# A change to a kernel

A Trainium2 kernel in raw Bass. Each change is traced through the code before it is run; then its result is given, and at the end why.

## The kernel

This version passes the check below. Parts that the changes do not touch are left out, as marked.

~~~python
import concourse.bass as bass
from concourse import mybir
from contextlib import ExitStack
F32 = mybir.dt.float32
FP16 = mybir.dt.float16
I32 = mybir.dt.int32
U32 = mybir.dt.uint32
ALU = mybir.AluOpType
ACT = mybir.ActivationFunctionType
AX = mybir.AxisListType
ds = bass.ds
def graph_layer_kernel(nc, x, src, dst, W0, b0, W1, b1, W2, b2, Wf, bf, Wqkv, Wout, gamma,
                       U_i, V_i, b_i, U_f, V_f, b_f, U_c, V_c, b_c, U_o, V_o, b_o, out):
    P = nc.NUM_PARTITIONS
    N, D = x.shape
    E = src.shape[0]
    KH = D // P
    NT = -(-N // P)
    NP = NT * P
    LAST = N - (NT - 1) * P
    HEADS, DH = 8, 32
    SCALE = DH ** -0.5
    EPS = 1e-5
    LAYERS = 3
    G, GR = 4, 32
    UG, SU = 6, 3
    BG = UG * SU
    NG = BG * (-(-N // (BG * G)))
    NU = NG // UG
    ND = NG * G
    US = NT * G
    ET = -(-E // P)
    EL = E - (ET - 1) * P
    ER = (E - P) // GR + 2
    EB = -(-ER // P)
    NGP = -(-NG // 64) * 64
    HG = NGP // 2
    CW = 512
    CHUNKS = [(c, min(CW, ND - c)) for c in range(0, ND, CW)]
    CH, L, UN = 32, 80, 8
    USED = -(-N // L)
    WARM = 3
    SKIP = UN
    COARSE = 7 * UN
    TOL = 2.0 ** -15
    TC = 4
    GW = KH * CH
    assert CH * L == NP and (NT - 2) % 3 == 0
    y_dram = nc.dram_tensor("y_dram", (NP, 2 * D), FP16, kind="Internal").ap()
    ctx = ExitStack()
    with ctx:
        def sb(name, shape, dt):
            return ctx.enter_context(nc.sbuf_tensor(name, shape, dt))
        def sem(name):
            return ctx.enter_context(nc.semaphore(name))
        ps = [ctx.enter_context(nc.psum_tensor(f"bank{i}", [P, 512], F32)) for i in range(8)]
        X = sb("X", [P, NT, D], F32)
        hT = sb("hT", [P, KH, NP], F32)
        AT = sb("AT", [P, NT, ND], FP16)
        Yp = sb("Yp", [P, NT, 2, D], FP16)
        rz = sb("rz", [P, ND + ND // 2], F32)
        inv = rz[:, 0:ND]
# ... lines 63 to 65 left out
        tmp = sb("tmp", [P, KH, CW], F32)
        ident = sb("ident", [P, P], F32)
        ones_h = sb("ones_h", [P, P], FP16)
        ones_f = sb("ones_f", [P, P], F32)
# ... lines 70 to 75 left out
        flag = sb("flag", [1, 4], I32)
# ... lines 77 to 79 left out
        gen_iota = sb("gen_iota", [P, CW], I32)
        gen_src = sb("gen_src", [P, 1], U32)
        gen_dst = sb("gen_dst", [P, 1], I32)
        gen_col = sb("gen_col", [P, 1], F32)
        norms = sb("norms", [P, 3], F32)
        bound = sb("bound", [P, 3], F32)
        scale = sb("scale", [P, LAYERS, 2], I32)
        scale_f = scale[:, :, :].bitcast(F32)
        expo = sb("expo", [P, 1], I32)
        degree = sb("degree", [1, 4, 8], F32)
        at32 = AT[:, :, :].rearrange("p a b -> p (a b)").bitcast(F32)
        yp32 = Yp[:, :, :, :].rearrange("p a b c -> p (a b c)").bitcast(F32)
        cut = [0]
        def early(n):
            cut[0] += n
            return at32[:, cut[0] - n:cut[0]]
        wqkv = early(KH * 3 * D).rearrange("p (k n) -> p k n", k=KH)
        wout = early(KH * D).rearrange("p (k n) -> p k n", k=KH)
        gam = early(D)
# ... lines 99 to 117 left out
        def build(n32):
            cut2[0] += n32
            assert cut2[0] <= ND + ND // 2
            return rz[:, cut2[0] - n32:cut2[0]]
        onehot_u = build(2 * BG * US // 2).bitcast(FP16).rearrange("p (b g n) -> p b g n", b=2, g=BG)
        onehot_a = build(2 * BG * P // 2).bitcast(FP16).rearrange("p (b g n) -> p b g n", b=2, g=BG)
# ... lines 124 to 130 left out
        inside = sb("inside", [P, NGP], FP16)
# ... lines 132 to 165 left out
        h_hi = st[:, 12 * GW:13 * GW].bitcast(FP16).rearrange("p (b n) -> p b n", b=2)
        h_lo = st[:, 13 * GW:14 * GW].bitcast(FP16).rearrange("p (b n) -> p b n", b=2)
        names = """x_last_loaded wmix_loaded mixvec_loaded edges_loaded bias_loaded
        const_ready iota_ready x_bn x_stat var_done std_done rstd_done xn_ready xt_done xt_copied
        kv_done k_copied kmax_done kmaxb_ready kshift_done kexp_done v_copied v_ones ctx_done
        ctx_den ctx_norm ctx_tr ctx_trc ctxw_done ctxw_copied
        q_done qmax_done qsub_done qexp_done qsum_done qrec_done qn_done qt_done qt_copied
        att_done att_copied att_bn att_stats att_std att_rstd att_n att_added bf_added
        raw_set dve_step first_ready less_done starts_sum start_lo start_ready row_hot edge_fields fields_done
        inside_ready pair_ready hot_ready counts_done counts_stored
        cnt_done inv_a inv_done some_done
        wd_done y_done y_hi y_lo cat_added agg_done u_done t1_done t2_done t3_done h_done
        mean2_done norm_ready norm_sum scale_ready
        std2_done rstd2_done x2_bn x2_stat xn2_ready xt2_done xt2_copied
        u_loaded v_loaded gb_loaded g_done g_stored g_wrap v_hi v_lo st_init
        cg_done ci_done co_done gg_done gi_done go_done hc_done c_done tc_done hhi_done h_f32
        hlo_done end_diff end_total end_max end_tr end_flag shift_c noted
        gen_cols gen_hots gen_used y_stored gen_iota_ready graph_flag
        scan_done ht_done y_added out_stored warm_done""".split()
        S = {n: sem(n) for n in names}
# ... lines 186 to 191 left out
        XT = -(-(NT - 1) // (LAYERS + 1))
        ST, FT = 8, 12
        block = ctx.enter_context(nc.Block())
        def col(t):
            return slice(t * P, (t + 1) * P)
        NC = len(CHUNKS)
        def degree_bank(c):
            return ps[(4 + c) % 8]
        def edge_tiles(eng, body):
            body(0, P, True, False)
            with eng.Fori(1, ET - 1) as t:
                body(t, P, False, False)
            body(ET - 1, EL, False, True)
# ... lines 205 to 228 left out
        TW = TC * L
        def gate_input_order(transpose, gates):
            t = 0
            for s in range(-1, NP // TW):
                while t < min(NT, -(-(s + 2) * TW // P)):
                    transpose(t)
                    t += 1
                if s >= 0:
                    gates(s)
# ... lines 238 to 340 left out
                def body(t, rows, first, last):
                    n = p * ET + t
                    pool.wait_ge(S["gen_used"], n + 1)
                    if rows == P:
                        s_, d_ = src[ds(t * P, P)], dst[ds(t * P, P)]
                    else:
                        s_, d_ = src[(ET - 1) * P:E], dst[(ET - 1) * P:E]
                    pool.dma_start(gen_src[0:rows, :], s_.bitcast(U32).rearrange("(p o) -> p o", o=1)) \
                        .then_inc(S["gen_edges", p // NC], 16)
                    pool.dma_start(gen_dst[0:rows, :], d_.rearrange("(p o) -> p o", o=1)) \
                        .then_inc(S["gen_edges", p // NC], 16)
                    if gather:
                        pool.wait_ge(S["gen_edges", p // NC], (t + (p % NC * ET + 1)) * 32)
                        pool.sem_inc(S["noted"], 1)
                        nc.gpsimd.indirect_dma_start(
                            out=gen_rows[0:rows, :], out_offset=None, in_=y_dram[:, :],
                            in_offset=bass.IndirectOffsetOnAxis(ap=gen_src[0:rows, 0:1], axis=0)) \
                            .then_inc(S["gen_gathered", p // NC], 16)
# ... lines 359 to 374 left out
            def transposed_copies(done, copied, dest):
                for t in range(NT):
                    act.wait_ge(S[done], t + 1)
                    nc.scalar.copy(dest[:, :, col(t)], ps[t % 2][:, 0:D].rearrange("p (k n) -> p k n", k=KH)) \
                        .then_inc(S[copied], 1)
# ... lines 380 to 414 left out
            def first_parts(l):
                act.wait_ge(S["scale_ready"], l + 1)
                for t in range(NT):
                    n = l * NT + t
                    act.wait_ge(S["y_done"], n + 1)
                    nc.scalar.activation(Yp[:, t, 0, :], ps[t % 2][:, 0:D], ACT.Identity,
                                         scale=scale_f[:, l, 0:1]).then_inc(S["y_hi"], 1)
# ... lines 422 to 440 left out
            def copy_transposed(t):
                act.wait_ge(S["xt2_done"], t + 1)
                nc.scalar.copy(hT[:, :, col(t)], ps[4 + t % 2][:, 0:D].rearrange("p (k n) -> p k n", k=KH)) \
                    .then_inc(S["xt2_copied"], 1)
            def store_gates(s):
                for b in range(3 * KH):
                    n = s * 3 * KH + b
                    act.wait_ge(S["g_done"], n + 1)
                    dest = xg[:, 0:L, b * CH + TC * s:b * CH + TC * s + TC].rearrange("p t c -> p c t")
                    nc.scalar.activation(dest, ps[n % 4][:, 0:TW].rearrange("p (c t) -> p c t", c=TC),
                                         ACT.Identity, bias=gcol[:, b // KH, b % KH:b % KH + 1]) \
                        .then_inc(S["g_stored"], 1)
# ... lines 453 to 472 left out
        def _(dve):
# ... lines 474 to 477 left out
            nc.vector.memset(v1[:, :, :, P:P + 1], 1.0).then_inc(S["v_ones"], 1)
            def norm_stats(data, ready, done, stats):
                for t in range(NT):
                    ready(t)
                    if t >= 2:
                        dve.wait_ge(S[stats], t - 1)
                    nc.vector.bn_stats(bn6[:, t % 2, :], data[:, t, :]).then_inc(S[done], 1)
                    dve.wait_ge(S[done], t + 1)
                    nc.vector.bn_aggr(stat[:, t, :], bn6[:, t % 2, :]).then_inc(S[stats], 1)
                dve.wait_ge(S[stats], NT)
            def x_ready(t):
                if t % XT == 0 and t < NT - 1:
                    dve.wait_ge(S["x_loaded", t // XT], 16)
                if t == NT - 1:
                    dve.wait_ge(S["x_last_loaded"], 16)
            norm_stats(X, x_ready, "x_bn", "x_stat")
            nc.vector.tensor_scalar(mean[:, :], stat[:, :, 1], EPS, None, ALU.add).then_inc(S["var_done"], 1)
            dve.wait_ge(S["std_done"], 1)
            nc.vector.reciprocal(rstd[:, :], rstd[:, :]).then_inc(S["rstd_done"], 1)
            dve.wait_ge(S["rstd_done"], 1)
            for t in range(NT):
                if t >= 2:
                    dve.wait_ge(S["xt_done"], t - 1)
                nc.vector.tensor_scalar(xn[:, t % 2], X[:, t, :], stat[:, t, 0:1], rstd[:, t:t + 1],
                                        ALU.subtract, ALU.mult).then_inc(S["xn_ready"], 1)
            done = [0]
            log_p, log_g = P.bit_length() - 1, G.bit_length() - 1
            def step(ins):
                done[0] += 1
                ins.then_inc(S["dve_step"], 1)
                dve.wait_ge(S["dve_step"], done[0])
            def rows_below():
                dve.wait_ge(S["edges_loaded"], 96)
                nc.vector.tensor_copy(first[:, :], draw[:, :, 0]).then_inc(S["first_ready"], 1)
                dve.wait_ge(S["first_ready"], 1)
                dve.wait_ge(S["iota_ready"], 12)
                for b in range(EB):
                    nc.vector.tensor_scalar(less[:, b, :], begin[:, :], first[:, b:b + 1], None, ALU.is_gt) \
                        .then_inc(S["less_done"], 1)
            def source_fields():
                nc.vector.tensor_scalar(f_i, sraw, log_p, log_g, ALU.arith_shift_right, ALU.arith_shift_left) \
                    .then_inc(S["edge_fields"], 1)
                nc.vector.tensor_scalar(f_j, draw, G - 1, None, ALU.bitwise_and).then_inc(S["edge_fields"], 1)
                dve.wait_ge(S["edge_fields"], 2)
                nc.vector.tensor_tensor(f_i, f_i, f_j, ALU.bitwise_or).then_inc(S["edge_fields"], 1)
                dve.wait_ge(S["edge_fields"], 3)
                nc.vector.tensor_copy(edge_u, f_i).then_inc(S["edge_fields"], 1)
            def other_fields():
                nc.vector.tensor_scalar(sraw, sraw, P - 1, None, ALU.bitwise_and).then_inc(S["edge_fields"], 1)
                nc.vector.tensor_scalar(draw, draw, log_g, None, ALU.arith_shift_right).then_inc(S["edge_fields"], 1)
                dve.wait_ge(S["edge_fields"], 6)
                nc.vector.tensor_copy(edge_a, sraw).then_inc(S["edge_fields"], 1)
                nc.vector.tensor_copy(edge_g, draw).then_inc(S["edge_fields"], 1)
            def start_rows():
                dve.wait_ge(S["starts_sum"], 1)
                for h in range(2):
                    nc.vector.tensor_scalar(start[:, h * HG:(h + 1) * HG], ps[h][:, 0:HG], -1.0, 0.0,
                                            ALU.add, ALU.max).then_inc(S["start_ready"], 1)
                dve.wait_ge(S["start_ready"], 2)
                for b in range(EB):
                    nc.vector.tensor_scalar(less[:, b, :], start[:, :], row_no[:, b:b + 1], None, ALU.is_equal) \
                        .then_inc(S["row_hot"], 1)
            def window_pairs():
                dve.wait_ge(S["fields_done"], 3)
                for h in range(2):
                    g_ = slice(h * HG, (h + 1) * HG)
                    nc.vector.tensor_tensor(inside[:, g_], ps[6 + h][:, 0:HG], group[:, g_], ALU.is_equal) \
                        .then_inc(S["inside_ready"], 1)
                for h in range(2):
                    g_ = slice(h * HG, (h + 1) * HG)
                    nc.vector.tensor_copy(pair_u[:, g_, :], ps[h][:, 0:HG].unsqueeze(2).to_broadcast([P, HG, 2])) \
                        .then_inc(S["pair_ready"], 1)
                dve.wait_ge(S["inside_ready"], 2)
                for h in range(2):
                    g_ = slice(h * HG, (h + 1) * HG)
                    nc.vector.scalar_tensor_tensor(out=pair_a[:, g_, :],
                                                   in0=ps[4 + h][:, 0:HG].unsqueeze(2).to_broadcast([P, HG, 2]),
                                                   scalar=1.0,
                                                   in1=inside[:, g_].unsqueeze(2).to_broadcast([P, HG, 2]),
                                                   op0=ALU.add, op1=ALU.mult).then_inc(S["pair_ready"], 1)
            def weight_norms(l):
                dve.wait_ge(S["wd_loaded", l], 16)
                dve.wait_ge(S["wcat_loaded", l], 16)
                lower, d_ = Wcat[:, l % 2, :, 0:D], Wd[:, l % 2]
                nc.vector.tensor_tensor(d_, d_, lower, ALU.subtract).then_inc(S["wd_done"], 1)
                dve.wait_ge(S["wd_done"], l + 1)
                square = tmp[:, 0, 0:KH * D] if l == 0 else squares
                sq = square.rearrange("p (k n) -> p k n", k=KH)
                for i, w_ in enumerate((d_, lower)):
                    step(nc.vector.tensor_tensor(sq, w_, w_, ALU.mult))
                    step(nc.vector.tensor_reduce(norms[:, i:i + 1], sq, AX.XY, ALU.add))
                step(nc.vector.tensor_tensor(square[:, 0:KH], bcol[:, l, :], bcol[:, l, :], ALU.mult))
                nc.vector.tensor_reduce(norms[:, 2:3], square[:, 0:KH], AX.X, ALU.add) \
                    .then_inc(S["norm_ready"], 1)
            def set_scale(l):
                dve.wait_ge(S["norm_sum"], l + 1)
                total = ps[1][:, 0:3]
                step(nc.vector.tensor_tensor(bound[:, 1:2], bound[:, 0:1], total[:, 1:2], ALU.mult))
                step(nc.vector.tensor_scalar(expo[:, :], bound[:, 1:2].bitcast(I32), 23, None,
                                             ALU.arith_shift_right))
                step(nc.vector.tensor_scalar(expo[:, :], expo[:, :], -125.0, None, ALU.add))
                step(nc.vector.tensor_scalar(expo[:, :], expo[:, :], 1, None, ALU.arith_shift_right))
                step(nc.vector.tensor_scalar(expo[:, :], expo[:, :], -1.0, 15.0 + 127.0, ALU.mult, ALU.add))
                step(nc.vector.tensor_scalar(expo[:, :], expo[:, :], 127.0, None, ALU.min))
                step(nc.vector.tensor_scalar(scale[:, l, 0:1], expo[:, :], 23, None, ALU.arith_shift_left))
                step(nc.vector.tensor_scalar(expo[:, :], expo[:, :], -1.0, 254.0, ALU.mult, ALU.add))
                step(nc.vector.tensor_scalar(scale[:, l, 1:2], expo[:, :], 23, None, ALU.arith_shift_left))
                step(nc.vector.tensor_copy(norms[:, :], total))
                step(nc.vector.tensor_tensor(bound[:, 1:2], norms[:, 0:1], norms[:, 1:2], ALU.add))
                step(nc.vector.tensor_tensor(bound[:, 1:2], bound[:, 1:2], bound[:, 0:1], ALU.mult))
                step(nc.vector.tensor_scalar(bound[:, 1:2], bound[:, 1:2], 2.0, None, ALU.mult))
                step(nc.vector.tensor_tensor(bound[:, 0:1], bound[:, 1:2], norms[:, 2:3], ALU.add))
                step(nc.vector.tensor_scalar(bound[:, 0:1], bound[:, 0:1], 2.0, None, ALU.mult))
                nc.vector.tensor_scalar(bound[:, 0:1], bound[:, 0:1], 1.0, None, ALU.mult) \
                    .then_inc(S["scale_ready"], 1)
# ... lines 593 to 603 left out
                    other_fields()
                if t == ST + 2:
                    start_rows()
                if t == FT + 4:
                    window_pairs()
            dve.wait_ge(S["bias_loaded"], 48)
            step(nc.vector.memset(bound[:, :], float(D)))
            weight_norms(0)
            set_scale(0)
            dve.wait_ge(S["kmaxb_ready"], 1)
            for t in range(NT):
                rows = LAST if t == NT - 1 else P
                if t >= 2:
                    dve.wait_ge(S["kexp_done"], t - 1)
                nc.vector.tensor_tensor(kshift[0:rows, t % 2], kraw[0:rows, t, :], kmaxb[0:rows],
                                        ALU.subtract).then_inc(S["kshift_done"], 1)
            dve.wait_ge(S["ctx_done"], NT)
            dve.wait_ge(S["iota_ready"], 5)
            for k in range(KH):
                nc.vector.reciprocal(den[:, 2 * k:2 * k + 1], ps[2 + k][:, P:P + 1]).then_inc(S["ctx_den"], 1)
                dve.wait_ge(S["ctx_den"], 2 * k + 1)
                nc.vector.tensor_scalar(den[:, 2 * k + 1:2 * k + 2], den[:, 2 * k:2 * k + 1], SCALE, None,
                                        ALU.mult).then_inc(S["ctx_den"], 1)
                dve.wait_ge(S["ctx_den"], 2 * k + 2)
                nc.vector.scalar_tensor_tensor(out=ctxn[:, k, :], in0=ps[2 + k][:, 0:P],
                                               scalar=den[:, 2 * k + 1:2 * k + 2], in1=hmask,
                                               op0=ALU.mult, op1=ALU.mult).then_inc(S["ctx_norm"], 1)
            def heads(ap):
                return ap.rearrange("p (h c) -> p h c", c=DH)
            def spread(ap):
                return ap.unsqueeze(2).to_broadcast([P, HEADS, DH])
            for t in range(NT + 3):
# ... lines 636 to 650 left out
                if was:
                    dve.wait_ge(S["qsum_done"], t)
                    nc.vector.reciprocal(qmx[:, c, 2, :], qmx[:, c, 1, :]).then_inc(S["qrec_done"], 1)
                if t >= 3:
                    dve.wait_ge(S["att_copied"], t - 2)
# ... lines 656 to 658 left out
                if was:
# ... lines 660 to 662 left out
                    nc.vector.tensor_tensor(heads(qn[:, c]), heads(qs[:, c]), spread(qmx[:, c, 2, :]),
                                            ALU.mult).then_inc(S["qn_done"], 1)
                if t >= 3:
                    dve.wait_ge(S["att_bn"], t - 2)
# ... lines 667 to 669 left out
            dve.wait_ge(S["att_std"], 1)
            nc.vector.reciprocal(rstd[:, :], rstd[:, :]).then_inc(S["att_rstd"], 1)
            dve.wait_ge(S["att_rstd"], 1)
            dve.wait_ge(S["bf_added"], 1)
            def second_part(l, t):
                n = l * NT + t
                if l < LAYERS:
                    dve.wait_ge(S["y_hi"], n + 1)
                    nc.vector.scalar_tensor_tensor(out=Yp[:, t, 1, :], in0=ps[t % 2][:, 0:D],
                                                   scalar=scale_f[:, l, 0:1], in1=Yp[:, t, 0, :],
                                                   op0=ALU.mult, op1=ALU.subtract).then_inc(S["y_lo"], 1)
                else:
                    dve.wait_ge(S["y_done"], n + 1)
# ... lines 683 to 694 left out
            for t in range(NT + 1):
# ... lines 696 to 699 left out
                if t:
                    dve.wait_ge(S["att_n"], t)
                    nc.vector.scalar_tensor_tensor(out=X[:, t - 1, :], in0=att[:, t - 1, :],
                                                   scalar=rstd[:, t - 1:t], in1=X[:, t - 1, :],
                                                   op0=ALU.mult, op1=ALU.add).then_inc(S["att_added"], 1)
                    second_part(0, t - 1)
            def halves(ap, count):
                return ap.rearrange("p (n o) -> p n o", o=2).unsqueeze(1).to_broadcast([P, BG, count, 2])
            dve.wait_ge(S["pair_ready"], 4)
            for n in range(NG // BG):
                if n >= 2:
                    dve.wait_ge(S["counts_done"], (n - 1) * SU)
                g_ = slice(n * BG, (n + 1) * BG)
                for hot, iota, pair, w in ((onehot_u, iota_u, pair_u, US), (onehot_a, iota_a, pair_a, P)):
                    nc.vector.tensor_tensor(hot[:, n % 2].rearrange("p g (n o) -> p g n o", o=2),
                                            halves(iota[:, :], w // 2),
                                            pair[:, g_, :].unsqueeze(2).to_broadcast([P, BG, w // 2, 2]),
                                            ALU.is_equal).then_inc(S["hot_ready"], 1)
            def bounds(c, n):
                c0, w = CHUNKS[c]
                dve.wait_ge(S["cnt_done"], n)
                nc.vector.tensor_scalar(tmp[:, c % 2, 0:w], degree_bank(c)[:, 0:w], 1.0, None, ALU.max) \
                    .then_inc(S["inv_a"], 1)
                nc.vector.tensor_scalar(some[:, c0:c0 + w], degree_bank(c)[:, 0:w], 1.0, None, ALU.min) \
                    .then_inc(S["some_done"], 1)
            def inverse(c, n):
                c0, w = CHUNKS[c]
                dve.wait_ge(S["inv_a"], n)
                nc.vector.reciprocal(inv[:, c0:c0 + w], tmp[:, c % 2, 0:w]).then_inc(S["inv_done"], 1)
            for c, (c0, w) in enumerate(CHUNKS):
                bank = degree_bank(c)[0:1, 0:w]
                dve.wait_ge(S["cnt_done"], c + 1)
                for row, op in enumerate((ALU.add, ALU.max)):
                    nc.vector.tensor_reduce(degree[:, row, c:c + 1], bank, AX.X, op).then_inc(S["dve_step"], 1)
            done[0] += 2 * NC
            dve.wait_ge(S["dve_step"], done[0])
            step(nc.vector.tensor_reduce(degree[:, 2, 0:1], degree[:, 0, 0:NC], AX.X, ALU.add))
            step(nc.vector.tensor_reduce(degree[:, 2, 1:2], degree[:, 1, 0:NC], AX.X, ALU.max))
            step(nc.vector.tensor_scalar(degree[:, 2, 2:3], degree[:, 2, 0:1], float(E), None, ALU.is_equal))
            step(nc.vector.tensor_scalar(degree[:, 2, 3:4], degree[:, 2, 1:2], 2048.0, None, ALU.is_lt))
            nc.vector.tensor_tensor(flag[0:1, 1:2], degree[:, 2, 2:3], degree[:, 2, 3:4], ALU.mult) \
                .then_inc(S["graph_flag"], 1)
            for c in range(NC):
                bounds(c, c + 1)
                inverse(c, c + 1)
            def hot_rows(p):
                c0, w = CHUNKS[p % NC]
                def body(t, rows, first, last):
                    n = p * ET + t
                    dve.wait_ge(S["gen_edges", p // NC], (t + (p % NC * ET + 1)) * 32)
                    nc.vector.tensor_scalar(gen_col[0:rows, :], gen_dst[0:rows, :], -float(c0), None, ALU.add) \
                        .then_inc(S["gen_cols"], 1)
                    dve.wait_ge(S["gen_cols"], n + 1)
                    nc.vector.tensor_scalar(gen_hot[0:rows, 0:w], gen_iota[0:rows, 0:w], gen_col[0:rows, 0:1],
                                            None, ALU.is_equal).then_inc(S["gen_hots"], 1)
                edge_tiles(dve, body)
            for l in range(LAYERS + 1):
# ... lines 757 to 760 left out
                    break
                if l == 0:
                    dve.wait_ge(S["graph_flag"], 1)
                    exact = dve.value_load(flag[0:1, 1:2], min_val=0, max_val=1)
                    with dve.If(exact < 1):
                        dve.wait_ge(S["gen_iota_ready"], 1)
                        for c in range(NC):
                            hot_rows(c)
                            bounds(c, NC + c + 1)
                            inverse(c, NC + c + 1)
                        dve.wait_ge(S["inv_done"], 2 * NC)
                        dve.nop()
                    dve.nop()
                dve.wait_ge(S["inv_done"], len(CHUNKS))
                for c, (c0, w) in enumerate(CHUNKS):
                    m = l * len(CHUNKS) + c
                    with dve.If(exact < 1):
                        hot_rows(NC + m)
                        dve.nop()
                    dve.wait_ge(S["agg_done"], m + 1)
                    if c:
                        dve.wait_ge(S["h_done"], m * KH)
                    else:
                        dve.wait_ge(S["y_lo"], (l + 1) * NT)
                    for k in range(KH):
                        nc.vector.scalar_tensor_tensor(
                            out=tmp[:, k, 0:w], in0=ps[(2 if c % 2 == 0 else 6) + k][:, 0:w],
                            scalar=scale_f[:, l, 1:2], in1=inv[:, c0:c0 + w], op0=ALU.mult, op1=ALU.mult) \
                            .then_inc(S["t1_done"], 1)
                    dve.wait_ge(S["u_done"], m + 1)
                    for k in range(KH):
                        dve.wait_ge(S["t1_done"], m * KH + k + 1)
                        nc.vector.tensor_tensor(tmp[:, k, 0:w], tmp[:, k, 0:w], ps[4 + k][:, 0:w],
                                                ALU.add).then_inc(S["t2_done"], 1)
                    for k in range(KH):
                        dve.wait_ge(S["t2_done"], m * KH + k + 1)
                        nc.vector.scalar_tensor_tensor(out=tmp[:, k, 0:w], in0=tmp[:, k, 0:w],
                                                       scalar=bcol[:, l, k:k + 1], in1=some[:, c0:c0 + w],
                                                       op0=ALU.add, op1=ALU.mult).then_inc(S["t3_done"], 1)
                    if l + 1 < LAYERS and c == 1:
                        weight_norms(l + 1)
                    if l + 1 < LAYERS and c == 2:
                        set_scale(l + 1)
            dve.wait_ge(S["x2_stat"], NT)
            nc.vector.tensor_scalar(mean[:, :], stat[:, :, 1], EPS, None, ALU.add).then_inc(S["mean2_done"], 1)
            dve.wait_ge(S["std2_done"], 1)
            nc.vector.reciprocal(rstd[:, :], rstd[:, :]).then_inc(S["rstd2_done"], 1)
            dve.wait_ge(S["rstd2_done"], 1)
            for t in range(NT):
                if t >= 2:
                    dve.wait_ge(S["xt2_done"], t - 1)
                nc.vector.tensor_scalar(xn2[:, t % 2], X[:, t, :], stat[:, t, 0:1], rstd[:, t:t + 1],
                                        ALU.subtract, ALU.mult).then_inc(S["xn2_ready"], 1)
            dve.wait_ge(S["v_loaded"], 48)
            nc.vector.tensor_copy(Vhi, Vraw).then_inc(S["v_hi"], 1)
# ... lines 816 to 827 left out
            def kc(ap):
                return ap.rearrange("p (k c) -> p k c", k=KH)
            before = hist[:, :, 0:CH * L].rearrange("p k (c t) -> p k c t", t=L)
            behind = hist[:, :, 1:CH * L + 1].rearrange("p k (c t) -> p k c t", t=L)
            def steps(r, first, end, full):
                with dve.Fori(first // UN, end // UN) as j:
                    n = r * L + j * UN - SKIP
                    for u in range(UN):
# ... lines 836 to 842 left out
                        nc.vector.tensor_tensor_scan(pairs[:, new].rearrange("p n o -> p (n o)"),
                                                     factors.rearrange("p n o -> p (n o)"),
                                                     terms.rearrange("p n o -> p (n o)"),
                                                     0.0, ALU.mult, ALU.add).then_inc(S["c_done"], 1)
                        dve.wait_ge(S["tc_done"], n + (u + 1))
                        nc.vector.tensor_tensor(h_hi[:, new], go, tc, ALU.mult) \
# ... lines 849 to 854 left out
            def after(r, look):
# ... lines 856 to 858 left out
                if look is not None:
# ... lines 860 to 864 left out
                    nc.vector.tensor_reduce(moved[:, 0:1], diff[:, :, :, 1:USED], AX.XYZ, ALU.max,
                                            apply_absolute_value=True).then_inc(S["end_max"], 1)
                    dve.wait_ge(S["end_tr"], look)
                    nc.vector.tensor_reduce(warm[:, 0:1], ps[6][0:1, 0:P], AX.X, ALU.max) \
# ... lines 869 to 888 left out
        def _(pe):
            def transposes(ready, done, copied, src_):
                for t in range(NT):
                    pe.wait_ge(S[ready], t + 1)
                    if t >= 2:
                        pe.wait_ge(S[copied], t - 1)
                    for k in range(KH):
                        ins = nc.tensor.transpose(ps[t % 2][:, col(k)], src_[:, t % 2, col(k)], ident[:, :])
                    ins.then_inc(S[done], 1)
            pe.wait_ge(S["iota_ready"], 10)
            transposes("xn_ready", "xt_done", "xt_copied", xn)
            def node_product(bank, t, w, off=0):
                for k in range(KH):
                    ins = nc.tensor.matmul(bank[:, off:off + w.shape[2]], hT[:, k, col(t)], w[:, k, :],
                                           start=(k == 0), stop=(k == KH - 1))
                return ins
            def sum_norms(l):
                pe.wait_ge(S["norm_ready"], l + 1)
                nc.tensor.matmul(ps[1][:, 0:3], ones_f[:, :], norms[:, :], start=True, stop=True) \
                    .then_inc(S["norm_sum"], 1)
# ... lines 909 to 927 left out
                                ins = nc.tensor.matmul(ps[bank + h][:, 0:HG], f[:, b, :],
                                                       less[:, b, h * HG:(h + 1) * HG],
                                                       start=(b == 0), stop=(b == EB - 1))
                        ins.then_inc(S["fields_done"], 1)
            def q_product(t):
                if t >= 2:
                    pe.wait_ge(S["qsub_done"], t - 1)
                node_product(ps[t % 2], t, wqkv[:, :, 0:D]).then_inc(S["q_done"], 1)
            pe.wait_ge(S["pair_ready"], 4)
            sum_norms(0)
            q_product(0)
            pe.wait_ge(S["scale_ready"], 1)
            q_product(1)
            pe.wait_ge(S["v_copied"], NT)
            pe.wait_ge(S["v_ones"], 1)
            for t in range(NT):
                rows = LAST if t == NT - 1 else P
                pe.wait_ge(S["kexp_done"], t + 1)
                for k in range(KH):
                    ins = nc.tensor.matmul(ps[2 + k][:, 0:P + 1], kexp[0:rows, t % 2, col(k)],
                                           v1[0:rows, t, k, :], start=(t == 0), stop=(t == NT - 1))
# ... lines 949 to 978 left out
            def y_tiles(l):
                if l < LAYERS:
                    pe.wait_ge(S["wcat_loaded", l], 16)
                pe.wait_ge(S["wf_loaded", l], 16)
                if l < LAYERS:
                    pe.wait_ge(S["scale_ready"], l + 1)
                for t in range(NT):
                    n = l * NT + t
                    if l and t * P % CW == 0:
                        pe.wait_ge(S["h_done"], ((l - 1) * NC + t * P // CW + 1) * KH)
                    if n >= 2:
                        pe.wait_ge(S["cat_added"], n - 1)
                    if l < LAYERS:
                        ins = node_product(ps[t % 2], t, Wcat[:, l % 2, :, :])
                    else:
                        ins = node_product(ps[t % 2], t, Wcat[:, l % 2, :, D:2 * D], D)
                    ins.then_inc(S["y_done"], 1)
            pe.wait_ge(S["qsub_done"], NT)
            y_tiles(0)
            for n in range(NU):
                if n % SU == 0:
                    pe.wait_ge(S["hot_ready"], 2 * (n // SU + 1))
                if n >= 4:
                    pe.wait_ge(S["counts_stored"], n - 3)
                for i in range(UG):
                    g = n % SU * UG + i
                    ins = nc.tensor.matmul(ps[n % 4][:, i * US:(i + 1) * US], onehot_a[:, n // SU % 2, g, :],
                                           onehot_u[:, n // SU % 2, g, :], start=True, stop=True)
                ins.then_inc(S["counts_done"], 1)
            def degrees(c):
                c0, w = CHUNKS[c]
                for s in range(NT):
                    ins = nc.tensor.matmul(degree_bank(c)[:, 0:w], ones_h[:, :], AT[:, s, c0:c0 + w],
                                           start=(s == 0), stop=(s == NT - 1))
                ins.then_inc(S["cnt_done"], 1)
            def edge_products(p, outs):
                w = CHUNKS[p % NC][1]
                def body(t, rows, first, last):
                    n = p * ET + t
                    pe.wait_ge(S["gen_hots"], n + 1)
                    if p >= NC:
                        pe.wait_ge(S["gen_gathered", p // NC], (t + (p % NC * ET + 1)) * 16)
                    for i, (bank, lhs, begin, end) in enumerate(outs):
                        ins = nc.tensor.matmul(bank[:, 0:w], lhs[0:rows], gen_hot[0:rows, 0:w],
                                               start=first and begin, stop=last and end)
                    ins.then_inc(S["gen_used"], 1)
                edge_tiles(pe, body)
            pe.wait_ge(S["counts_stored"], NU)
            for c in range(NC):
                degrees(c)
            for l in range(LAYERS + 1):
                if l:
                    y_tiles(l)
                if l == LAYERS:
                    break
                if l == 0:
                    pe.wait_ge(S["graph_flag"], 1)
                    exact = pe.value_load(flag[0:1, 1:2], min_val=0, max_val=1)
                    with pe.If(exact < 1):
                        pe.sem_inc(S["gen_used"], 1)
                        pe.wait_ge(S["some_done"], NC)
                        for c in range(NC):
                            edge_products(c, [(degree_bank(c), ones_h, True, True)])
                            pe.drain().then_inc(S["cnt_done"], 1)
                        pe.wait_ge(S["some_done"], 2 * NC)
                        pe.drain()
                    pe.nop()
                pe.wait_ge(S["y_lo"], (l + 1) * NT)
                pe.wait_ge(S["wd_done"], l + 1)
                for c, (c0, w) in enumerate(CHUNKS):
# ... lines 1049 to 1052 left out
                    def block_products(s, start, stop):
                        for part in range(2):
                            for k in range(KH):
                                lhs = Yp[:, ds(s, 1), part, col(k)].rearrange("p s n -> p (s n)")
                                rhs = AT[:, ds(s, 1), c0:c0 + w].rearrange("p s n -> p (s n)")
                                ins = nc.tensor.matmul(ps[base + k][:, 0:w], lhs, rhs,
                                                       start=start and part == 0, stop=stop and part == 1)
                        return ins
                    with pe.If(exact > 0):
                        block_products(0, True, False)
                        with pe.Fori(0, (NT - 2) // 3) as j:
                            for s in range(1, 4):
                                block_products(j * 3 + s, False, False)
                        block_products(NT - 1, False, True).then_inc(S["agg_done"], 1)
                    with pe.Else():
                        edge_products(NC + m, [(ps[base + k], gen_rows[:, part * D + k * P:part * D + (k + 1) * P],
# ... lines 1069 to 1072 left out
                    else:
                        pe.wait_ge(S["some_done"], NC)
                    for k in range(KH):
                        for h in range(KH):
# ... lines 1077 to 1081 left out
            def transpose(t):
                pe.wait_ge(S["xn2_ready"], t + 1)
                if t >= 2:
                    pe.wait_ge(S["xt2_copied"], t - 1)
                for k in range(KH):
                    ins = nc.tensor.transpose(ps[4 + t % 2][:, col(k)], xn2[:, t % 2, col(k)], ident[:, :])
                ins.then_inc(S["xt2_done"], 1)
            def gate_products(s):
                pe.wait_ge(S["xt2_copied"], min(NT, -(-(s + 1) * TW // P)))
                if s == 0:
                    pe.wait_ge(S["u_loaded"], 48)
                for b in range(3 * KH):
                    n = s * 3 * KH + b
                    if n >= 4:
                        pe.wait_ge(S["g_stored"], n - 3)
                    for k in range(KH):
                        ins = nc.tensor.matmul(ps[n % 4][:, 0:TW], Ucat[:, k, col(b)],
                                               hT[:, k, s * TW:(s + 1) * TW], start=(k == 0), stop=(k == KH - 1))
                    ins.then_inc(S["g_done"], 1)
# ... lines 1101 to 1103 left out
            def preload(u, t):
                row = xg[:, ds(t, 1), :].rearrange("p t n -> p (t n)")
                for g in range(3):
                    nc.tensor.matmul(ps[2 * g + u % 2][:, 0:GW], ident[:, :], row[:, g * GW:(g + 1) * GW],
                                     start=True, stop=False, skip_group_check=True)
            def steps(r, first, end, full):
                with pe.Fori(first // UN, end // UN) as j:
                    nh = r * (L + 1) + j * UN - SKIP
                    for u in range(UN):
                        def add(b, h, weights, last=False):
                            bank, o = ps[b // KH * 2 + u % 2], b % KH * CH
                            for k in range(KH):
                                for i, w in enumerate(weights):
                                    ins = nc.tensor.matmul(bank[:, o:o + CH], w[:, k, col(b)],
                                                           h[:, u % 2, k * CH:(k + 1) * CH], start=False,
                                                           stop=last and k == KH - 1, skip_group_check=True)
                            return ins
                        pe.wait_ge(S["hhi_done"], nh + (u + 1))
                        if not full:
                            for pair, done in (((2, 3), "cg_done"), ((0, 1), "ci_done"), ((4, 5), "co_done")):
                                if done == "co_done":
                                    pe.wait_ge(S["hlo_done"], nh + (u + 1))
                                for b in pair:
                                    ins = add(b, h_hi, (Vhi,), True)
                                ins.then_inc(S[done], 1)
                            preload(u + 1, j * UN + (u + 1))
                            continue
# ... lines 1131 to 1142 left out
            def after(r, look):
                if look is not None:
                    pe.wait_ge(S["end_max"], look)
                    nc.tensor.transpose(ps[6][0:1, 0:P], moved[:, 0:1], ident[:, :]).then_inc(S["end_tr"], 1)
# ... lines 1147 to 1156 left out
_INS = ["x", "src", "dst", "L0_gnn_W0", "L0_gnn_b0", "L0_gnn_W1", "L0_gnn_b1", "L0_gnn_W2", "L0_gnn_b2",
# ... lines 1158 to 1160 left out
def kernel(**inputs):
# ... lines 1162 to 1166 left out
    for name in _INS:
        a = np.ascontiguousarray(inputs[name])
        arrays[f"in_{name}"] = a
        args.append(nc.dram_tensor(f"in_{name}", a.shape, mybir.dt.from_np(a.dtype), kind="ExternalInput").ap())
    out = nc.dram_tensor("out", inputs["x"].shape, F32, kind="ExternalOutput").ap()
# ... lines 1172 to 1175 left out
~~~

## The check

Each version is built for the chip and then run in the instruction-level simulator with its race detector on. The run must end, and the outputs must be finite and agree with the reference within bounds. A version can fail by a data race, a semaphore race, a deadlock, NaN or inf, wrong values, a read of memory that it has not written, or a refusal by the build. The simulator fills memory that was never written with NaN and refuses most reads of bytes that still belong to an earlier tile. The race detector takes semaphore waits and drains, with what follows from them, as order. Queue order serves between TensorE's matmuls and transposes, except in the row-tile case below; on another engine it does not order a compute instruction's write after an earlier compute instruction's read, whatever the distance. It also counts as data races, when nothing orders them, two engines on one PSUM bank and 32-partition quadrant, reads included; two matmuls from different row tiles of one tiling mode into one bank and quadrant; and two Pool instructions in which different Q7 cores both read or both write the same 16 partitions, the cores being counted from each operand's start partition. A wait on an engine's compute instruction covers its earlier compute instructions. Most reads of SBUF or PSUM bytes last written under another tensor's name are refused, padding included.

## Change 1, to the kernel above

~~~diff
--- before.py
+++ after.py
@@ -86,7 +86,7 @@
         scale = sb("scale", [P, LAYERS, 2], I32)
         scale_f = scale[:, :, :].bitcast(F32)
         expo = sb("expo", [P, 1], I32)
-        degree = sb("degree", [1, 4, 8], F32)
+        counted = sb("counted", [P, 2], F32)
         at32 = AT[:, :, :].rearrange("p a b -> p (a b)").bitcast(F32)
         yp32 = Yp[:, :, :, :].rearrange("p a b c -> p (a b c)").bitcast(F32)
         cut = [0]
@@ -172,7 +172,7 @@
         q_done qmax_done qsub_done qexp_done qsum_done qrec_done qn_done qt_done qt_copied
         att_done att_copied att_bn att_stats att_std att_rstd att_n att_added bf_added
         raw_set dve_step first_ready less_done starts_sum start_lo start_ready row_hot edge_fields fields_done
-        inside_ready pair_ready hot_ready counts_done counts_stored
+        inside_ready inside_sum counted_all pair_ready hot_ready counts_done counts_stored
         cnt_done inv_a inv_done some_done
         wd_done y_done y_hi y_lo cat_added agg_done u_done t1_done t2_done t3_done h_done
         mean2_done norm_ready norm_sum scale_ready
@@ -548,6 +548,7 @@
                     nc.vector.tensor_copy(pair_u[:, g_, :], ps[h][:, 0:HG].unsqueeze(2).to_broadcast([P, HG, 2])) \
                         .then_inc(S["pair_ready"], 1)
                 dve.wait_ge(S["inside_ready"], 2)
+                nc.vector.tensor_reduce(counted[:, 0:1], inside[:, :], AX.X, ALU.add).then_inc(S["inside_sum"], 1)
                 for h in range(2):
                     g_ = slice(h * HG, (h + 1) * HG)
                     nc.vector.scalar_tensor_tensor(out=pair_a[:, g_, :],
@@ -610,6 +611,9 @@
             step(nc.vector.memset(bound[:, :], float(D)))
             weight_norms(0)
             set_scale(0)
+            dve.wait_ge(S["counted_all"], 1)
+            step(nc.vector.tensor_scalar(counted[0:1, 1:2], ps[7][0:1, 0:1], float(E), None, ALU.is_equal))
+            nc.vector.tensor_copy(flag[0:1, 1:2], counted[0:1, 1:2]).then_inc(S["graph_flag"], 1)
             dve.wait_ge(S["kmaxb_ready"], 1)
             for t in range(NT):
                 rows = LAST if t == NT - 1 else P
@@ -718,30 +722,17 @@
             def bounds(c, n):
                 c0, w = CHUNKS[c]
                 dve.wait_ge(S["cnt_done"], n)
-                nc.vector.tensor_scalar(tmp[:, c % 2, 0:w], degree_bank(c)[:, 0:w], 1.0, None, ALU.max) \
+                nc.vector.tensor_scalar(inv[:, c0:c0 + w], degree_bank(c)[:, 0:w], 1.0, None, ALU.max) \
                     .then_inc(S["inv_a"], 1)
                 nc.vector.tensor_scalar(some[:, c0:c0 + w], degree_bank(c)[:, 0:w], 1.0, None, ALU.min) \
                     .then_inc(S["some_done"], 1)
-            def inverse(c, n):
+            def inverse(c):
                 c0, w = CHUNKS[c]
-                dve.wait_ge(S["inv_a"], n)
-                nc.vector.reciprocal(inv[:, c0:c0 + w], tmp[:, c % 2, 0:w]).then_inc(S["inv_done"], 1)
-            for c, (c0, w) in enumerate(CHUNKS):
-                bank = degree_bank(c)[0:1, 0:w]
-                dve.wait_ge(S["cnt_done"], c + 1)
-                for row, op in enumerate((ALU.add, ALU.max)):
-                    nc.vector.tensor_reduce(degree[:, row, c:c + 1], bank, AX.X, op).then_inc(S["dve_step"], 1)
-            done[0] += 2 * NC
-            dve.wait_ge(S["dve_step"], done[0])
-            step(nc.vector.tensor_reduce(degree[:, 2, 0:1], degree[:, 0, 0:NC], AX.X, ALU.add))
-            step(nc.vector.tensor_reduce(degree[:, 2, 1:2], degree[:, 1, 0:NC], AX.X, ALU.max))
-            step(nc.vector.tensor_scalar(degree[:, 2, 2:3], degree[:, 2, 0:1], float(E), None, ALU.is_equal))
-            step(nc.vector.tensor_scalar(degree[:, 2, 3:4], degree[:, 2, 1:2], 2048.0, None, ALU.is_lt))
-            nc.vector.tensor_tensor(flag[0:1, 1:2], degree[:, 2, 2:3], degree[:, 2, 3:4], ALU.mult) \
-                .then_inc(S["graph_flag"], 1)
+                nc.vector.reciprocal(inv[:, c0:c0 + w], inv[:, c0:c0 + w]).then_inc(S["inv_done"], 1)
+            dve.wait_ge(S["counts_done"], NU)
             for c in range(NC):
                 bounds(c, c + 1)
-                inverse(c, c + 1)
+            dve.wait_ge(S["inv_a"], NC)
             def hot_rows(p):
                 c0, w = CHUNKS[p % NC]
                 def body(t, rows, first, last):
@@ -767,17 +758,19 @@
                         for c in range(NC):
                             hot_rows(c)
                             bounds(c, NC + c + 1)
-                            inverse(c, NC + c + 1)
-                        dve.wait_ge(S["inv_done"], 2 * NC)
+                        dve.wait_ge(S["inv_a"], 2 * NC)
                         dve.nop()
                     dve.nop()
-                dve.wait_ge(S["inv_done"], len(CHUNKS))
+                    inverse(0)
+                    inverse(1)
                 for c, (c0, w) in enumerate(CHUNKS):
                     m = l * len(CHUNKS) + c
                     with dve.If(exact < 1):
                         hot_rows(NC + m)
                         dve.nop()
                     dve.wait_ge(S["agg_done"], m + 1)
+                    if l == 0:
+                        dve.wait_ge(S["inv_done"], c + 1)
                     if c:
                         dve.wait_ge(S["h_done"], m * KH)
                     else:
@@ -797,6 +790,8 @@
                         nc.vector.scalar_tensor_tensor(out=tmp[:, k, 0:w], in0=tmp[:, k, 0:w],
                                                        scalar=bcol[:, l, k:k + 1], in1=some[:, c0:c0 + w],
                                                        op0=ALU.add, op1=ALU.mult).then_inc(S["t3_done"], 1)
+                    if l == 0 and c + 2 < NC:
+                        inverse(c + 2)
                     if l + 1 < LAYERS and c == 1:
                         weight_norms(l + 1)
                     if l + 1 < LAYERS and c == 2:
@@ -934,8 +929,12 @@
                     pe.wait_ge(S["qsub_done"], t - 1)
                 node_product(ps[t % 2], t, wqkv[:, :, 0:D]).then_inc(S["q_done"], 1)
             pe.wait_ge(S["pair_ready"], 4)
+            pe.wait_ge(S["inside_sum"], 1)
             sum_norms(0)
+            nc.tensor.matmul(ps[7][:, 0:1], ones_f[:, :], counted[:, 0:1], start=True, stop=True) \
+                .then_inc(S["counted_all"], 1)
             q_product(0)
+            pe.wait_ge(S["graph_flag"], 1)
             pe.wait_ge(S["scale_ready"], 1)
             q_product(1)
             pe.wait_ge(S["v_copied"], NT)
@@ -995,16 +994,6 @@
                     ins.then_inc(S["y_done"], 1)
             pe.wait_ge(S["qsub_done"], NT)
             y_tiles(0)
-            for n in range(NU):
-                if n % SU == 0:
-                    pe.wait_ge(S["hot_ready"], 2 * (n // SU + 1))
-                if n >= 4:
-                    pe.wait_ge(S["counts_stored"], n - 3)
-                for i in range(UG):
-                    g = n % SU * UG + i
-                    ins = nc.tensor.matmul(ps[n % 4][:, i * US:(i + 1) * US], onehot_a[:, n // SU % 2, g, :],
-                                           onehot_u[:, n // SU % 2, g, :], start=True, stop=True)
-                ins.then_inc(S["counts_done"], 1)
             def degrees(c):
                 c0, w = CHUNKS[c]
                 for s in range(NT):
@@ -1023,9 +1012,22 @@
                                                start=first and begin, stop=last and end)
                     ins.then_inc(S["gen_used"], 1)
                 edge_tiles(pe, body)
+            for n in range(NU):
+                if n % SU == 0:
+                    pe.wait_ge(S["hot_ready"], 2 * (n // SU + 1))
+                if n >= 4:
+                    pe.wait_ge(S["counts_stored"], n - 3)
+                for i in range(UG):
+                    g = n % SU * UG + i
+                    ins = nc.tensor.matmul(ps[n % 4][:, i * US:(i + 1) * US], onehot_a[:, n // SU % 2, g, :],
+                                           onehot_u[:, n // SU % 2, g, :], start=True, stop=True)
+                ins.then_inc(S["counts_done"], 1)
+                for c in range(NC - 1):
+                    if n == -(-(CHUNKS[c][0] + CW) // (UG * G)) + 3:
+                        pe.wait_ge(S["counts_stored"], n - 3)
+                        degrees(c)
             pe.wait_ge(S["counts_stored"], NU)
-            for c in range(NC):
-                degrees(c)
+            degrees(NC - 1)
             for l in range(LAYERS + 1):
                 if l:
                     y_tiles(l)
~~~

### Trace

1. The hunks in order.
   - `degree` [1,4,8] goes; `counted` [P,2] F32 comes.
   - Semaphores `inside_sum` and `counted_all` are added.
   - `window_pairs` reduces `inside` into `counted[:, 0:1]`.
   - After `set_scale(0)` the DVE reads `ps[7][0:1, 0:1]`, then writes `counted[0:1, 1:2]` and `flag[0:1, 1:2]`, and raises `graph_flag`.
   - `bounds` writes `inv` instead of `tmp`; `inverse` works in place; the degree checks go; waits on `counts_done` and `inv_a` come.
   - Layer 0 calls `inverse(0)` and `inverse(1)` first, then `inverse(c + 2)` per chunk, with `inv_done` waits.
   - PE adds a matmul into bank 7 and waits on `inside_sum` and `graph_flag`.
   - The PE counts loop moves below two definitions and takes in `degrees(0..3)`.

2. Sizes. `CH * L` is 2560, so NT is 20. The left-out inputs do not give N; NT = 20 bounds it at 2433 to 2560, and N = 2500 serves as the sample. NG = 18*35 = 630, NU = 105, ND = 2520, NGP = 640, HG = 320, KH = 2 (`yp32`, 512-wide products), NC = 5 with widths 512 four times and 472. SBUF shrinks: 8 bytes replace 128 per partition.

3. Is `counted` fully written before PE reads it? `inside` is written by two halves, columns 0..319 and 320..639, which is all of it. `dve.wait_ge(S["inside_ready"], 2)` precedes the reduce. The reduce has fp16 input and F32 output, so its sum of at most 640 ones is exact. PE holds `pe.wait_ge(S["inside_sum"], 1)` before the matmul reading `counted[:, 0:1]`. The column written later, `counted[0:1, 1:2]`, is a different word, so PE's read and DVE's write do not meet.

4. Does the total mean the same as the old sum of degrees? `pair_a` is (a + 1) times `inside`, so an edge outside its group matches nothing. Each counted entry is thus one inside entry. Groups 630..639 lie above any dst >> 2 (at most 624) and add zero. The total equals E exactly when every edge lies in its group's window. The dropped limit 2048 is implied: one window has 128 entries. Integers of this size are exact in F32 while E is below 2^24. `tensor_copy` turns 1.0 into int32 1.

5. Bank 7. Its last printed reader is `ps[6 + h]` in `window_pairs`; PE waits `pair_ready` 4 and `inside_sum`, both later on the DVE. PE writes `ps[7][:, 0:1]`, DVE waits `counted_all`, and the single-element read is followed by `graph_flag`, which PE awaits before `q_product(1)`. Between the write and that wait PE issues only `q_product(0)`, into bank 0, whose `pair_u` reader is done. `set_scale(0)` reads bank 1, and bank 1 is next written after `scale_ready`. The matmul is a complete start/stop group on its own bank. The bank of the K/V products is in left-out lines.

6. Can the new waits lock? DVE order: `norm_ready`, wait `norm_sum`, `scale_ready`, wait `counted_all`, `graph_flag`, then `kmaxb_ready`. PE order: `pair_ready`, `inside_sum`, `sum_norms`, counted matmul, `q_product(0)`, wait `graph_flag`. DVE needs only those two matmuls, both issued before PE's wait. No cycle forms.

7. `dve_step` count: the removed `done[0] += 2 * NC` goes with ten removed increments, and the removed `step` calls carry their own. The new `step` adds one of each. `flag` is then copied from a word whose write was awaited.

8. Does `degrees(c)` inside the loop read unwritten AT columns? Iteration n yields 24 columns. For c = 0: ceil(512/24) = 22, fired at n = 25 after `counts_stored` 22, covering 528 columns. For c = 1: 43, n = 46, 1032 columns. For c = 2: 64, n = 67, 1536 columns exactly. For c = 3: 86, n = 89, 2064 against 2048. All fire below 105. Chunk 4 follows `counts_stored` 105, columns to 2520. The storing lines are left out; the printed DVE code raises no `counts_stored`, and Pool cannot reach PSUM.

9. Banks of these products: 4, 5, 6, 7, then 0; counts use 0..3. Bank 0's last count is n = 104, stored before `degrees(4)`. DVE's earlier reads of banks 4..7 precede `hot_ready`, which PE has awaited. DVE's `bounds` reads each bank after `cnt_done` c + 1, and `cnt_done` 1..5 rises in PE order.

10. Does writing `inv` early clobber the one-hots? `inv` is `rz[:, 0:2520]`; `onehot_u` takes 1440 words and `onehot_a` 2304, so both overlap `inv` and the top reaches 3744 of 3780. With `degrees(0)` now mid-loop, `cnt_done` 1 arrives while counts still read the one-hots. `dve.wait_ge(S["counts_done"], NU)` precedes every `bounds` and closes this: the products of all 105 iterations have finished. The views share the name `rz`.

11. In-place reciprocal. `dve.wait_ge(S["inv_a"], NC)` follows the five `bounds`, so `inverse` reads landed values. Counts for layer 0: c = 0 waits 1 and c = 1 waits 2, both issued before the loop; `inverse(2)` after chunk 0 meets wait 3; `inverse(3)` and `inverse(4)` meet 4 and 5. Columns of chunk c + 2 differ from those just read. Later layers follow the wait for 5. The fallback waits `inv_a` 10 first.

12. Without the old `graph_flag` barrier after the degree reads, can PE overwrite degree banks too soon? Chunk 0 aggregates into banks 2 and 3, after `counts_stored` 105. The products into `ps[4 + k]` sit behind `pe.wait_ge(S["some_done"], NC)`; the surrounding condition is partly left out. `some_done` comes after the `inv` instruction of the same chunk, so 5 covers all ten reads, and chunk 1's banks 6 and 7 come later. Outside the fallback, bank 0 returns in `y_tiles(1)`, after `h_done`.

13. `tmp`: its layer 0 first write in t1 now follows only `weight_norms(0)`, whose last read raised `norm_ready`, answered through `norm_sum`. `some` is read after the `inv_a` wait, and the `some` write of the last chunk is the instruction after the last `inv_a`. Is that one awaited? `dve.wait_ge(S["u_done"], m + 1)` follows PE's `some_done` 5 wait, before t3 reads `some`. This holds.

14. Weighing. The riskiest new access is `bounds` writing `inv` over the one-hots, closed by the `counts_done` NU wait. What remains is in left-out ACT and Pool lines: whether any leaned on the later `graph_flag` or on all of `inv_done`. No printed line shows a fault, so the forecast is that the version passes.

Verdict before the run: it passes the check (chance of passing: 84 in 100).

### Result

The version passed the check.

## Why change 1 passed

A near version failed with a data race:

~~~text
PsumBankConflict: PSUM bank conflict (core 0): DVE READ(bank1) and the earlier PE WRITE(bank1) both use PSUM bank 1, partitions 0-31, and nothing orders them: the earlier instruction is PE instruction #170 and engine DVE is only synchronized with PE instructions through #169.
Prior Instruction I-5936 :  PE Matmult out=[dt.float32@bank1_set+4:[[512, 128], [1, 1]]] in=[dt.float32@counted_set:[[2, 128], [1, 1]], dt.float32@ones_f_set:[[128, 128], [1, 128]]] start_tensor_calc=True stop_tensor_calc=True tile_size=(128, 128) tile_position=(0, 0)  update:S[counted_all]++1
[cut]
~~~

From that version to this one:

~~~diff
--- before.py
+++ after.py
@@ -613,5 +613,5 @@
             set_scale(0)
             dve.wait_ge(S["counted_all"], 1)
-            step(nc.vector.tensor_scalar(counted[0:1, 1:2], ps[1][0:1, 4:5], float(E), None, ALU.is_equal))
+            step(nc.vector.tensor_scalar(counted[0:1, 1:2], ps[7][0:1, 0:1], float(E), None, ALU.is_equal))
             nc.vector.tensor_copy(flag[0:1, 1:2], counted[0:1, 1:2]).then_inc(S["graph_flag"], 1)
             dve.wait_ge(S["kmaxb_ready"], 1)
@@ -932,5 +932,5 @@
             pe.wait_ge(S["inside_sum"], 1)
             sum_norms(0)
-            nc.tensor.matmul(ps[1][:, 4:5], ones_f[:, :], counted[:, 0:1], start=True, stop=True) \
+            nc.tensor.matmul(ps[7][:, 0:1], ones_f[:, :], counted[:, 0:1], start=True, stop=True) \
                 .then_inc(S["counted_all"], 1)
             q_product(0)
~~~

The delicate place is the new one-column product that PE issues directly after `sum_norms(0)`. DVE's `set_scale(0)` reads `total = ps[1][:, 0:3]` twice, and waits only for `norm_sum`, which the first matmul raises. The wait for `counted_all` comes after `set_scale(0)`. While those reads run, nothing holds the second matmul back.

In the near version that matmul wrote `ps[1][:, 4:5]`. The message names PE instruction #170, with output at `bank1_set+4` and update `counted_all`, and says DVE is synchronized only through #169, likely the `sum_norms` matmul. The DVE read is likely one of `set_scale(0)`'s, since the read after `counted_all` is ordered. Different columns do not help: the check and the PSUM page of the Trainium skill both judge by bank and 32-partition quadrant.

The passing line `nc.tensor.matmul(ps[7][:, 0:1], ...` moves the write to a bank that `set_scale(0)` does not touch. The earlier DVE readers of bank 7 in `window_pairs` are covered by `pair_ready` and `inside_sum`. The new read waits for `counted_all`, and PE waits for `graph_flag` before `q_product(1)`. Bank 1 is next written there, after `scale_ready`.

The trace in hindsight. The forecast was right. Step 5 decided it: it gave the bank 7 write its waits on both sides and noted that `set_scale(0)` reads bank 1, written next after `scale_ready`. Step 14 ranked the `bounds` write over the one-hots as riskiest; that place is closed by `counts_done` NU, while the near run broke at the bank choice. Steps 5, 8, 12 and 14 left K/V banks, the storing lines, the `some_done` condition, and ACT and Pool uses to lines not printed. The pass settles those for the simulator's check, not for the chip, which was not run.

To carry over. When a second matmul is placed right behind one whose result another engine is still reading, check that it writes another PSUM bank or 32-partition quadrant or waits for that reader, or that the reader waits for both matmuls; separate columns of one bank and quadrant are not enough.
